# A change to a kernel

A Trainium2 kernel in raw Bass. Each change is traced through the code before it is run; then its result is given, and at the end why.

## The inputs

From the reference program:

~~~python
kernel_name = 'mk_decoder_postln_d1_seqx_r8_f8f59e'
~~~

The reference program's inputs, by name, type and shape:

~~~text
x: float32 [16, 100, 128]
ctx_1024: float32 [16, 1444, 128]
fside_Bx16_0: float32 [16, 16]
L0_attn_g_norm: float32 [128]
L0_attn_w_qkv: float32 [128, 384]
L0_attn_b_qkv: float32 [384]
L0_attn_w_proj: float32 [128, 128]
L0_attn_b_proj: float32 [128]
L0_xattn_ln1_w: float32 [128]
L0_xattn_ln1_b: float32 [128]
L0_xattn_ln2_w: float32 [128]
L0_xattn_ln2_b: float32 [128]
L0_xattn_Wq: float32 [128, 1024]
L0_xattn_Wkv: float32 [128, 2048]
L0_xattn_Wout: float32 [1024, 128]
L0_ffn_w_q: float32 [128, 2048]
L0_ffn_bn_gamma: float32 [2048]
L0_ffn_bn_beta: float32 [2048]
L0_ffn_keys: float32 [8, 32, 2, 128]
L0_ffn_down_embed: float32 [1024, 128]
L0_ffn_up_embed: float32 [1024, 128]
~~~

## The kernel

This version passes the check below. Parts that the changes do not touch are left out, as marked.

~~~python
from contextlib import ExitStack
import concourse.bass as bass
from concourse import mybir
F32 = mybir.dt.float32
F16 = mybir.dt.float16
BF16 = mybir.dt.bfloat16
U32 = mybir.dt.uint32
ALU = mybir.AluOpType
ACT = mybir.ActivationFunctionType
AX_X = mybir.AxisListType.X
P = 128
B, S, D = 16, 100, 128
NT = B * S
G = 4
NG = B // G
T = 1444
TF = T // P
TR = T - TF * P
NTILE = TF + 1
H, DH = 16, 64
HQ = H * S
PW = NTILE * P
# ... lines 23 to 26 left out
ATT_SCALE = LN3 / float(D) ** 0.5
# ... lines 28 to 32 left out
def front(nc, a, m, ps):
    with ExitStack() as ctx:
        def sb(name, shape, dt=F32):
            return ctx.enter_context(nc.sbuf_tensor(name, shape, dt))
# ... lines 37 to 59 left out
        var2, rstd2, shift2 = (sb(n, [S, NG, 2, G]) for n in ("var2", "rstd2", "shift2"))
        wk_t, wq_t, wv_t, wout = (sb(n, [DH, H, D]) for n in ("wk_t", "wq_t", "wv_t", "wout"))
        wk_d, ksum = sb("wk_d", [D, H, DH]), sb("ksum", [D, H])
        prod = sb("prod", [D, H, D])
# ... lines 64 to 66 left out
        cx = m["context"]
        w2h, sc1, kb, x1 = m["w2h"], m["sc1"], m["kb"], m["x1"]
        qa_hi, qa_lo, ln_hi, ln_lo = m["qa_hi"], m["qa_lo"], m["ln_hi"], m["ln_lo"]
        ld_x = [sem(f"ld_x{c}") for c in range(NG)]
# ... lines 71 to 81 left out
        prod_ps, prod_done, qa_ps, qa_hi_done, qa_lo_done = (sem(n) for n in ("prod_ps", "prod_done", "qa_ps", "qa_hi_done", "qa_lo_done"))
        wvo_ps, wvo_done, w2_ps = sem("wvo_ps"), sem("wvo_done"), sem("w2_ps")
        ksum_done, kb_ps, kbar_done = sem("ksum_done"), sem("kb_ps"), sem("kbar_done")
        block = ctx.enter_context(nc.Block())
        def bank(k, parts, shape):
            names = " ".join("abc"[: len(shape)])
            n = 1
            for s in shape:
                n *= s
            v = ps[0:parts, k, 0:n]
            if len(shape) == 1:
                return v
            return v.rearrange(f"p ({names}) -> p {names}", **dict(zip("abc", shape)))
        def of(c):
            return slice(c * G, (c + 1) * G)
# ... lines 97 to 100 left out
        first, second = Batch(None, 0), Batch(None, 1)
# ... lines 102 to 104 left out
        def _(sp):
            def tokens_in(c):
                sp.dma_start(x_tok[:, of(c), :], a["x"].rearrange("b s d -> s b d")[:, of(c), :]).then_inc(ld_x[c], 16)
# ... lines 108 to 113 left out
            context_load(sp, cx, a, first)
# ... lines 115 to 119 left out
            sp.dma_start(wv_t[:, :, :], a["wv_t"]).then_inc(ld_v, 16)
            sp.dma_start(wout[:, :, :], a["wout_t"]).then_inc(ld_v, 16)
            context_load(sp, cx, a, second)
            sp.dma_start(side[:, :, :].rearrange("p b h -> p (b h)"),
                         a["fside_Bx16_0"].rearrange("b h -> (b h)").rearrange("(a n) -> a n", a=1).to_broadcast([D, B * H])).then_inc(ld_side, 16)
            context_turned(sp, cx, first, 0)
            context_turned(sp, cx, first, 1)
        @block.gpsimd
        def _(pool):
            def tokens_rstd(c):
                pool.wait_ge(square_chain, 3 * c + 3)
                pool.tensor_tensor(out=rr[:, of(c)], in0=ms[:, of(c)], in1=nhalf[0:S, 0:G], op=ALU.pow).then_inc(rr_done, 1)
            def norm_rstd(c):
                pool.wait_ge(stats_chain, 4 * c + 4)
                pool.tensor_tensor(out=rstd2[:, c, :, :].rearrange("s r b -> s (r b)"), in0=var2[:, c, :, :].rearrange("s r b -> s (r b)"),
                                   in1=nhalf[0:S, 0:2 * G], op=ALU.pow).then_inc(rstd_done, 1)
# ... lines 136 to 140 left out
            context_init(pool, cx)
# ... lines 142 to 144 left out
            for c in range(NG):
                tokens_rstd(c)
            pool.wait_ge(const_chain, 3)
            pool.wait_ge(ld_w, LD_W)
            pool.tensor_scalar(fold_k[:, :], ident[:, :], w1_col[:, 0:1], None, ALU.mult).then_inc(fold_done, 1)
            pool.wait_ge(fold_done, 1)
            pool.tensor_scalar(fold_k[0:1, 1:D], w1_col[0:1, 0:1].to_broadcast([1, D - 1]), -1.0, None, ALU.mult).then_inc(fold_done, 1)
            pool.memset(fold_k[:, 0:1], 0.0).then_inc(fold_done, 1)
            pool.wait_ge(fold_done, 3)
            pool.tensor_copy(fold_v[:, :], fold_k[:, :]).then_inc(fold_done, 1)
# ... lines 155 to 166 stand in the diff
                act.wait_ge(rr_done, c + 1)
                for b in range(c * G, (c + 1) * G):
                    ins = act.activation(xr[:, b, :], x_tok[:, b, :], ACT.Identity, scale=rr[:, b:b + 1])
                ins.then_inc(xr_done, 1)
            def hT_out(c):
                act.wait_ge(hT_ps, c + 1)
                act.activation(hT[:, tok(c)], bank(c, D, (G * S,)), ACT.Identity, scale=g_col[:, 0:1]).then_inc(hT_done, 1)
            def v_out(c):
                act.wait_ge(v_ps, c + 1)
                act.activation(v_sb[:, of(c), :], bank(c, S, (G, D)), ACT.Copy).then_inc(v_done, 1)
            def exponents(c):
                act.wait_ge(max_chain, 2 * c + 2)
                for j in range(G):
                    b = c * G + j
                    act.activation(prob[:, b, :], bank(c, S, (G, S))[:, j, :], ACT.Exp, bias=nb[:, b:b + 1],
                                   scale=ATT_SCALE, accum_out=rs[:, b:b + 1]).then_inc(exp_done, 1)
            def probT_out(c):
                act.wait_ge(pT_ps, c + 1)
                act.activation(probT[:, of(c), :], bank(c, S, (G, S)), ACT.Copy).then_inc(pT_done, 1)
            def oT_out(c):
                act.wait_ge(o_ps, c + 1)
                act.activation(oT[:, tok(c)], bank(c, D, (G * S,)), ACT.Identity, bias=b_qkv[:, 2:3]).then_inc(o_done, 1)
            def twice_normed(c):
                act.wait_ge(shift_done, c + 1)
                for j in range(G):
                    ins = act.activation(xn[:, c * G + j, :], z[:, c * G + j, :], ACT.Identity,
                                         bias=shift2[:, c, 1, j:j + 1], scale=rstd2[:, c, 1, j:j + 1])
                ins.then_inc(xn_done, 1)
            def once_normed(c):
                for j in range(G):
                    act.activation(x1[:, c * G + j, :], z[:, c * G + j, :], ACT.Identity,
                                   bias=shift2[:, c, 0, j:j + 1], scale=rstd2[:, c, 0, j:j + 1])
            def queries_hi(c):
                act.wait_ge(ln_done, c + 1)
                act.activation(ln_hi[:, tok(c)], lnT[:, tok(c)], ACT.Copy).then_inc(ln_split, 1)
            def prod_out(k):
                act.wait_ge(prod_ps, k + 1)
                act.activation(prod[:, of(k), :], bank(4 + k, D, (4, D)), ACT.Copy).then_inc(prod_done, 1)
            def qa_hi_out(k):
                act.wait_ge(qa_ps, k + 1)
                act.activation(qa_hi[:, of(k), :], bank(4 + k, D, (4, D)), ACT.Copy, scale=QA).then_inc(qa_hi_done, 1)
            for c in range(NG):
                tokens_scaled(c)
                if c == 0:
                    act.wait_ge(ld_w, LD_W)
# ... lines 212 to 253 stand in the diff
            for k in range(NG):
                act.wait_ge(w2_ps, k + 1)
                act.activation(w2h[:, of(k), 0:D], bank(4 + k, D, (4, D)), ACT.Copy)
        @block.vector
        def _(dve):
            def squares(c):
                dve.wait_ge(ld_x[c], 16)
                if c:
                    dve.wait_ge(square_chain, 3 * c)
                dve.tensor_tensor(out=sq[:, :, :], in0=x_tok[:, of(c), :], in1=x_tok[:, of(c), :], op=ALU.mult).then_inc(square_chain, 1)
                dve.wait_ge(square_chain, 3 * c + 1)
                dve.tensor_reduce(ms[:, of(c)], sq[:, :, :], AX_X, ALU.add).then_inc(square_chain, 1)
                dve.wait_ge(square_chain, 3 * c + 2)
                dve.tensor_scalar(ms[:, of(c)], ms[:, of(c)], 1.0 / D, EPS_RMS, ALU.mult, ALU.add).then_inc(square_chain, 1)
            def doubled(c):
                dve.scalar_tensor_tensor(out=z[:, of(c), :], in0=x_tok[:, of(c), :], scalar=2.0, in1=wide(bp_row[:, :], G),
                                         op0=ALU.mult, op1=ALU.add).then_inc(x2b_done, 1)
            def rotated(c, n):
                dst = (qT, kT)[n]
                dve.wait_ge(qk_ps, 2 * c + n + 1)
                if c or n:
                    dve.wait_ge(qk_done, 2 * c + n)
                dve.scalar_tensor_tensor(out=rot_a[:, :, :], in0=bank(4 + 2 * n, D, (G, S)), scalar=b_qkv[:, n:n + 1],
                                         in1=wide(cos_t, G), op0=ALU.add, op1=ALU.mult).then_inc(rot_done, 1)
                dve.scalar_tensor_tensor(out=rot_b[:, :, :], in0=bank(5 + 2 * n, D, (G, S)), scalar=b_swap[:, n:n + 1],
                                         in1=wide(sin_t, G), op0=ALU.add, op1=ALU.mult).then_inc(rot_done, 1)
                dve.wait_ge(rot_done, 4 * c + 2 * n + 2)
                dve.tensor_tensor(out=dst[:, tok(c)].rearrange("d (a s) -> d a s", a=G),
                                  in0=rot_a[:, :, :], in1=rot_b[:, :, :], op=ALU.add).then_inc(qk_done, 1)
            def maxima(c):
                dve.wait_ge(sc_ps, c + 1)
                dve.tensor_reduce(mx[:, of(c)], bank(c, S, (G, S)), AX_X, ALU.max).then_inc(max_chain, 1)
                dve.wait_ge(max_chain, 2 * c + 1)
                dve.tensor_scalar(nb[:, of(c)], mx[:, of(c)], -ATT_SCALE, None, ALU.mult).then_inc(max_chain, 1)
            def weights(c):
                dve.wait_ge(exp_done, (c + 1) * G)
                dve.reciprocal(rc[:, of(c)], rs[:, of(c)]).then_inc(prob_chain, 1)
                dve.wait_ge(prob_chain, 2 * c + 1)
                dve.tensor_tensor(out=prob[:, of(c), :], in0=prob[:, of(c), :],
                                  in1=rc[:, of(c)].rearrange("s (b a) -> s b a", a=1).to_broadcast([S, G, S]),
                                  op=ALU.mult).then_inc(prob_chain, 1)
            def stats(c):
                dve.wait_ge(y_ps, c + 1)
                dve.wait_ge(x2b_done, c + 1)
                dve.tensor_tensor(out=z[:, of(c), :], in0=bank(c, S, (G, D)), in1=z[:, of(c), :], op=ALU.add).then_inc(stats_chain, 1)
                dve.wait_ge(stats_chain, 4 * c + 1)
                for j in range(G):
                    ins = dve.bn_stats(bst[:, c * G + j, :], z[:, c * G + j, :])
                ins.then_inc(stats_chain, 1)
                dve.wait_ge(stats_chain, 4 * c + 2)
                for j in range(G):
                    ins = dve.bn_aggr(mv[:, c * G + j, :], bst[:, c * G + j, :])
                ins.then_inc(stats_chain, 1)
                dve.wait_ge(stats_chain, 4 * c + 3)
                dve.tensor_scalar(var2[:, c, 0, :], mv[:, of(c), 1], EPS, None, ALU.add)
                dve.tensor_scalar(var2[:, c, 1, :], mv[:, of(c), 1], 1.0 + EPS, EPS * EPS, ALU.mult, ALU.add).then_inc(stats_chain, 1)
            def shifts(c):
                dve.wait_ge(rstd_done, c + 1)
                for r in range(2):
                    ins = dve.scalar_tensor_tensor(out=shift2[:, c, r, :], in0=mv[:, of(c), 0], scalar=-1.0, in1=rstd2[:, c, r, :],
                                                   op0=ALU.mult, op1=ALU.mult)
                ins.then_inc(shift_done, 1)
            def queries_out(c):
                dve.wait_ge(ln_ps, c + 1)
                dve.tensor_scalar(lnT[:, tok(c)], bank(c, D, (G * S,)), w2_col[:, 0:1], b2_col[:, 0:1],
                                  ALU.mult, ALU.add).then_inc(ln_done, 1)
            def queries_lo(c):
                dve.wait_ge(ln_split, c + 1)
                dve.tensor_tensor(out=ln_lo[:, tok(c)], in0=lnT[:, tok(c)], in1=ln_hi[:, tok(c)], op=ALU.subtract)
            def qa_lo_out(k):
                dve.wait_ge(qa_hi_done, k + 1)
                dve.scalar_tensor_tensor(out=qa_lo[:, of(k), :], in0=bank(4 + k, D, (4, D)), scalar=QA, in1=qa_hi[:, of(k), :],
                                         op0=ALU.mult, op1=ALU.subtract).then_inc(qa_lo_done, 1)
# ... lines 327 to 331 left out
            rotated(0, 0)
            rotated(0, 1)
            dve.wait_ge(ld_late, LD_LATE)
            doubled(0)
            doubled(1)
            dve.wait_ge(cx.init_done, 3)
            for part in range(4):
                context_stats(dve, cx, first, part)
# ... lines 340 to 386 stand in the diff
            dve.tensor_tensor(out=kb[:, :, :], in0=side[:, :, :],
                              in1=kbar[:, :].rearrange("d (a h) -> d a h", a=1).to_broadcast([D, B, H]), op=ALU.mult)
        @block.tensor
        def _(pe):
            def turned_x(c):
                pe.wait_ge(xr_done, c + 1)
                for j in range(G):
                    last = pe.transpose(bank(c, D, (G, S))[:, j, :], xr[:, c * G + j, :], ident[0:S, 0:S])
                last.then_inc(hT_ps, 1)
            def queries_keys(c, n):
                pe.wait_ge(hT_done, c + 1)
                if c:
                    pe.wait_ge(qk_done, 2 * (c - 1) + n + 1)
                pe.matmul(bank(4 + 2 * n, D, (G * S,)), w_qkv[:, n * D:(n + 1) * D], hT[:, tok(c)], start=True, stop=True)
                pe.matmul(bank(5 + 2 * n, D, (G * S,)), w_swap[:, n * D:(n + 1) * D], hT[:, tok(c)], start=True, stop=True).then_inc(qk_ps, 1)
            def values(c):
                pe.wait_ge(hT_done, c + 1)
                for j in range(G):
                    b = c * G + j
                    last = pe.matmul(bank(c, S, (G, D))[:, j, :], hT[:, b * S:(b + 1) * S], w_qkv[:, 2 * D:3 * D], start=True, stop=True)
                last.then_inc(v_ps, 1)
            def scores(c):
                pe.wait_ge(qk_done, 2 * (c + 1))
                pe.wait_ge(v_done, c + 1)
                for j in range(G):
                    bs = slice((c * G + j) * S, (c * G + j + 1) * S)
                    last = pe.matmul(bank(c, S, (G, S))[:, j, :], qT[:, bs], kT[:, bs], start=True, stop=True)
                last.then_inc(sc_ps, 1)
            def prob_turned(c):
                pe.wait_ge(prob_chain, 2 * c + 2)
                for j in range(G):
                    last = pe.transpose(bank(c, S, (G, S))[:, j, :], prob[:, c * G + j, :], ident[0:S, 0:S])
                last.then_inc(pT_ps, 1)
            def weighted(c):
                pe.wait_ge(pT_done, c + 1)
                for j in range(G):
                    b = c * G + j
                    last = pe.matmul(bank(c, D, (G, S))[:, j, :], v_sb[:, b, :], probT[:, b, :], start=True, stop=True)
                last.then_inc(o_ps, 1)
            def projected(c):
                pe.wait_ge(o_done, c + 1)
                for j in range(G):
                    b = c * G + j
                    last = pe.matmul(bank(c, S, (G, D))[:, j, :], oT[:, b * S:(b + 1) * S], w_proj[:, :], start=True, stop=True)
                last.then_inc(y_ps, 1)
            def ln_turned(c):
                pe.wait_ge(xn_done, c + 1)
                for j in range(G):
                    last = pe.transpose(bank(c, D, (G, S))[:, j, :], xn[:, c * G + j, :], ident[0:S, 0:S])
                last.then_inc(ln_ps, 1)
            def keys_with_queries(k):
                pe.wait_ge(qk_done, 2 * NG - 1 if k < 2 else 2 * NG)
                for j in range(4):
                    h = 4 * k + j
                    last = pe.matmul(bank(4 + k, D, (4, D))[:, j, :], wk_t[:, h, :], wq_t[:, h, :], start=True, stop=True)
                last.then_inc(prod_ps, 1)
            def keys_folded(k):
                pe.wait_ge(prod_done, k + 1)
# ... lines 445 to 450 stand in the diff
            queries_keys(0, 0)
            turned_x(1)
# ... lines 453 to 504 stand in the diff
            pe.wait_ge(wvo_done, NG)
            for k in range(NG):
                pe.matmul(bank(4 + k, D, (4 * D,)), fold_v[:, :], prod[:, of(k), :].rearrange("d h n -> d (h n)"), start=True, stop=True).then_inc(w2_ps, 1)
class Batch:
    def __init__(self, i, off):
        self.i, self.off = i, off
    def val(self, coef, const):
        v = coef * self.off + const
        return v if self.i is None else self.i * (2 * coef) + v
    def next(self, n=1):
        return Batch(self.i, self.off + n)
    def is_last(self):
        return self.i is None and self.off == B - 1
    @property
    def par(self):
        return self.off % 2
    def index(self):
        return self.val(1, 0)
class Context:
    def __init__(self, sb, sem):
        self.raw = [sb(f"raw{i}", [P, NTILE, D]) for i in range(2)]
        self.cst = sb("cst", [P, NTILE, 6])
        self.cmv = [sb(f"cmv{i}", [P, NTILE, 2]) for i in range(2)]
        self.cve = sb("cve", [P, NTILE])
        self.crs = [sb(f"crs{i}", [P, NTILE]) for i in range(2)]
        self.xh = sb("xh", [P, NTILE, D])
        self.xa_hi = [sb(f"xa_hi{i}", [P, NTILE, D], F16) for i in range(2)]
# ... lines 532 to 538 stand in the diff
        self.ctx_ld = [sem(f"ctx_ld{i}") for i in range(2)]
        self.init_done, self.ctx_stat, self.ctx_rstd, self.xh_done = (sem(n) for n in ("init_done", "ctx_stat", "ctx_rstd", "xh_done"))
        self.xa_hi_done, self.xa_lo_done = sem("xa_hi_done"), sem("xa_lo_done")
        self.xa_mix_done, self.rows_done = sem("xa_mix_done"), sem("rows_done")
        self.pv_done = sem("pv_done")
        self.dve_waited = sem("dve_waited")
def context_init(pool, c):
    pool.memset(c.xh[:, :, :], 1.0).then_inc(c.init_done, 1)
    for i in range(2):
        pool.memset(c.cmv[i][:, :, :], 1.0).then_inc(c.init_done, 1)
# ... lines 549 to 553 left out
def context_load(sp, c, a, bt):
    src = a["ctx_1024"][bass.ds(bt.index(), 1), :, :].rearrange("a t d -> (a t) d")
    sp.dma_start(c.raw[bt.par][:, 0:TF, :],
                 src[0:TF * P, :].rearrange("(p j) d -> p j d", j=TF)).then_inc(c.ctx_ld[bt.par], 16)
    for k in range(COPIES):
        sp.dma_start(c.raw[bt.par][k * TR:(k + 1) * TR, TF, :], src[TF * P:T, :]).then_inc(c.ctx_ld[bt.par], 16)
def context_stats(dve, c, bt, part):
    if part == 0:
        dve.wait_ge(c.ctx_ld[bt.par], bt.val(8 * (1 + COPIES), 16 * (1 + COPIES) - 8 * (1 + COPIES) * bt.par))
        if bt.off >= 2:
            dve.wait_ge(c.xh_done, bt.val(1, -1))
            dve.wait_ge(c.ctx_rstd, bt.val(1, 0))
    if part < 3:
        for n in range(4 * part, 4 * part + 4):
            r = rows_of(n)
            ins = dve.bn_stats(c.cst[0:r, n, :], c.raw[bt.par][0:r, n, :])
        if part == 2:
            ins.then_inc(c.ctx_stat, 1)
    else:
        dve.wait_ge(c.ctx_stat, bt.val(3, 1))
        dve.sem_inc(c.dve_waited, 1)
        for n in range(NTILE):
            r = rows_of(n)
            ins = dve.bn_aggr(c.cmv[bt.par][0:r, n, :], c.cst[0:r, n, :])
        ins.then_inc(c.ctx_stat, 1)
        dve.wait_ge(c.ctx_stat, bt.val(3, 2))
        if bt.off >= 1:
            dve.wait_ge(c.ctx_rstd, bt.val(1, 0))
        dve.tensor_scalar(c.cve[:, :], c.cmv[bt.par][:, :, 1], EPS, None, ALU.add).then_inc(c.ctx_stat, 1)
def context_rstd(pool, c, nhalf, bt):
    pool.wait_ge(c.ctx_stat, bt.val(3, 3))
    if bt.off >= 2:
        pool.wait_ge(c.xh_done, bt.val(1, -1))
    pool.tensor_tensor(out=c.crs[bt.par][:, :], in0=c.cve[:, :], in1=nhalf[:, 0:NTILE], op=ALU.pow).then_inc(c.ctx_rstd, 1)
def context_norm(dve, c, bt, part):
    if part == 0:
        dve.wait_ge(c.ctx_rstd, bt.val(1, 1))
        if bt.off >= 1:
            dve.wait_ge(c.xa_lo_done, bt.val(1, 0))
            dve.wait_ge(c.xa_mix_done, bt.val(1, 0))
    for n in range(4 * part, 4 * part + 4):
        r = rows_of(n)
        ins = dve.tensor_scalar(c.xh[0:r, n, 1:D], c.raw[bt.par][0:r, n, 1:D], c.cmv[bt.par][0:r, n, 0:1],
                                c.crs[bt.par][0:r, n:n + 1], ALU.subtract, ALU.mult)
    if part == 2:
# ... lines 599 to 616 stand in the diff
    sp.dma_start_transpose(dst[bt.par][:, :].rearrange("d (n q) -> d n q", q=P),
                           src[bt.par][:, :, :].rearrange("q n d -> q (n d)")).then_inc(c.xT_ld, 16)
def context_hi(act, c, bt):
    act.wait_ge(c.xh_done, bt.val(1, 1))
    if bt.off >= 2:
        act.wait_ge(c.pv_done, NM * (bt.off - 1))
    act.activation(c.xa_hi[bt.par][:, :, :], c.xh[:, :, :], ACT.Copy).then_inc(c.xa_hi_done, 1)
def context_mix(dve, c, bt):
    dve.wait_ge(c.xa_hi_done, bt.val(1, 1))
    if bt.off >= 2:
        dve.wait_ge(c.pv_done, NM * (bt.off - 1))
    dve.scalar_tensor_tensor(out=c.xa_mix[bt.par][:, :], in0=c.xa_hi[bt.par][:, TF, :], scalar=c.lo_rows[:, 0:1],
                             in1=c.xh[:, TF, :], op0=ALU.mult, op1=ALU.add).then_inc(c.xa_mix_done, 1)
def context_lo(pool, c, bt):
    pool.wait_ge(c.xa_hi_done, bt.val(1, 1))
    if bt.off >= 2:
        pool.wait_ge(c.pv_done, NM * (bt.off - 1))
    pool.tensor_tensor(out=c.xa_lo[bt.par][:, :, :], in0=c.xh[:, :, :], in1=c.xa_hi[bt.par][:, :, :],
                       op=ALU.subtract).then_inc(c.xa_lo_done, 1)
# ... lines 636 to 639 left out
E_BUF, P_BUF, N_BUF = 2, 3, 4
# ... lines 641 to 682 left out
def cross(nc, a, m, ps):
    with ExitStack() as ctx:
        def sb(name, shape, dt=F32):
            return ctx.enter_context(nc.sbuf_tensor(name, shape, dt))
# ... lines 687 to 695 left out
        nmax, bias = sb("nmax", [P, N_BUF]), sb("bias", [P, N_BUF])
# ... lines 697 to 703 left out
        cx = m["context"]
        xa_mix, xT_hi, xT_lo, xT_ld = cx.xa_mix, cx.xT_hi, cx.xT_lo, cx.xT_ld
        xa_hi, xa_lo, xh_done, xa_hi_done, xa_lo_done, pv_done, dve_waited = (
            cx.xa_hi, cx.xa_lo, cx.xh_done, cx.xa_hi_done, cx.xa_lo_done, cx.pv_done, cx.dve_waited)
# ... lines 708 to 723 left out
        def _(sp):
            def turn_context(b, half):
                if b >= 2:
                    sp.wait_ge(s_rdy, NM * (b - 1))
                context_turned(sp, cx, Batch(None, b), half)
# ... lines 729 to 741 left out
            sp.wait_ge(xh_done, 1)
            context_load(sp, cx, a, Batch(None, 2))
            sp.wait_ge(pad_done, P_BUF)
            for t in range(ALL_TILES):
# ... lines 746 to 748 left out
                if i == 0 and b + 3 < B:
                    sp.wait_ge(xh_done, b + 2)
                    context_load(sp, cx, a, Batch(None, b + 3))
# ... lines 752 to 756 left out
        def _(pool):
# ... lines 758 to 762 left out
            def queries_lo(b, g):
                cols = slice(g * 4 * S, (g + 1) * 4 * S)
                pool.wait_ge(q_hi_done, 4 * b + g + 1)
                if b >= 2:
                    pool.wait_ge(s_rdy, NM * (b - 1))
                pool.tensor_tensor(out=q_lo[b % 2][:, cols], in0=q32[:, cols], in1=q_hi[b % 2][:, cols],
                                   op=ALU.subtract).then_inc(q_lo_done, 1)
# ... lines 770 to 787 left out
            queries_lo(0, 0)
            for t in range(ALL_TILES + DRAIN):
# ... lines 790 to 795 left out
                for kind, of, g in jobs_of(t):
                    if kind == "q":
                        queries_lo(of, g)
                    elif g == len(Y_SLOTS) - 1:
                        y_rstd_pow(of)
# ... lines 801 to 804 left out
                if i == 8 and b + 2 < B:
                    context_rstd(pool, cx, nhalf, Batch(None, b + 2))
                if i in NORM_SLOTS and b + 2 < B:
                    context_norm(pool, cx, Batch(None, b + 2), NORM_SLOTS.index(i))
                if i == 5 and more:
                    context_lo(pool, cx, Batch(None, b + 1))
        @block.scalar
        def _(act):
            def exponent(t):
# ... lines 814 to 818 left out
                act.activation(e32[t % E_BUF][rows, :], score_banks(t)[rows, 0:T], ACT.Exp,
                               bias=bias[rows, t % N_BUF:t % N_BUF + 1]).then_inc(e_done, 1)
            def high_half(t):
# ... lines 822 to 825 left out
                act.activation(p[t % P_BUF][rows, 0:TF * P], e32[t % E_BUF][rows, 0:TF * P], ACT.Copy).then_inc(hi_done, 1)
# ... lines 827 to 829 left out
                act.activation(p[t % P_BUF][rows, TF * P:TF * P + 2 * TR].rearrange("q (c k) -> q c k", c=2),
                               e32[t % E_BUF][rows, TF * P:T].rearrange("q (c k) -> q c k", c=1).to_broadcast([n, 2, TR]),
                               ACT.Copy).then_inc(again_hi, 1)
            def take_values(t):
# ... lines 834 to 838 left out
                act.activation(uT[:, cols], ps[:, 6, 0:cols.stop - cols.start], ACT.Copy).then_inc(u_done, 1)
            def take_queries(b, g):
# ... lines 841 to 844 left out
                for j in range(4):
                    h = 4 * g + j
                    ins = act.activation(q32[:, h * S:(h + 1) * S], job_bank[:, j * S:(j + 1) * S], ACT.Identity,
                                         bias=kb_cur[:, h:h + 1], scale=sc_cur[:, h:h + 1])
                ins.then_inc(q_taken, 1)
            def queries_hi(b, g):
                cols = slice(g * 4 * S, (g + 1) * 4 * S)
                if b >= 2:
                    act.wait_ge(s_rdy, NM * (b - 1))
                act.wait_ge(q_taken, 4 * b + g + 1)
# ... lines 855 to 861 stand in the diff
                if 0 <= v < ALL_TILES and group_end(v):
                    take_values(v)
                if t < ALL_TILES:
                    exponent(t)
                asked = [j for j in jobs_of(t) if j[0] == "q"]
                for _, of, g in asked:
                    take_queries(of, g)
                if t < ALL_TILES:
                    high_half(t)
                for _, of, g in asked:
                    queries_hi(of, g)
                if i == 4 and b + 1 < B:
                    context_hi(act, cx, Batch(None, b + 1))
        @block.vector
        def _(dve):
            def maximum(t):
# ... lines 878 to 883 left out
                dve.tensor_scalar(bias[rows, k:k + 1], nmax[rows, k:k + 1], HEADROOM, None, ALU.add).then_inc(bias_done, 1)
# ... lines 885 to 912 left out
                    dve.wait_ge(y_taken, len(Y_SLOTS) * (b + 1))
                    dve.bn_stats(yst[:, :], acc[:, :]).then_inc(y_norm, 1)
                    dve.wait_ge(y_norm, 4 * b + 1)
                    dve.sem_inc(dve_waited, 1)
                    dve.bn_aggr(ymv[:, :], yst[:, :]).then_inc(y_norm, 1)
                    dve.wait_ge(y_norm, 4 * b + 2)
                    dve.tensor_scalar(yve[:, :], ymv[:, 1:2], EPS, None, ALU.add).then_inc(y_norm, 1)
# ... lines 920 to 925 stand in the diff
                    maximum(t)
                if 0 < t <= ALL_TILES and (t - 1) % NM not in POOL_LO:
                    low_half(t - 1)
                for kind, of, g in jobs_of(t):
                    if kind == "Y":
                        take_heads(of, g)
                if i in STAT_SLOTS and b + 2 < B:
                    context_stats(dve, cx, Batch(None, b + 2), STAT_SLOTS.index(i))
                if i == 6 and b + 1 < B:
                    context_mix(dve, cx, Batch(None, b + 1))
# ... lines 936 to 938 left out
        def _(pe):
# ... lines 940 to 957 left out
            def scores(t):
# ... lines 959 to 974 left out
            def values(t):
# ... lines 976 to 981 left out
                if i == 0:
                    pe.wait_ge(cx.xa_mix_done, b + 1)
# ... lines 984 to 994 left out
            for t in range(ALL_TILES + DRAIN):
                if t < ALL_TILES:
                    scores(t)
# ... lines 998 to 1007 left out
def ffn(nc, a, m, ps, out):
    with ExitStack() as ctx, ExitStack() as early:
        def sb(name, shape, dt=F32, until=ctx):
            return until.enter_context(nc.sbuf_tensor(name, shape, dt))
# ... lines 1012 to 1110 left out
        def _(pool):
# ... lines 1112 to 1141 left out
            def norm_rstd(i):
                nh, w = step_shape(i)
                pool.wait_ge(z_done, 3 * i + 3)
                pool.tensor_tensor(out=frs[0:w, 0:nh], in0=fve[0:w, 0:nh], in1=nhalf[0:w, 0:nh], op=ALU.pow).then_inc(z_rstd, 1)
            for i in range(NSTEP):
# ... lines 1147 to 1149 left out
                if i >= 2:
                    norm_rstd(i - 2)
            norm_rstd(NSTEP - 2)
            norm_rstd(NSTEP - 1)
        @block.scalar
        def _(act):
            def turned_out(k):
                act.wait_ge(x2T_ps, k + 1)
                act.activation(x2T[:, group(k)], ps[:, 7, 0:G * S], ACT.Copy).then_inc(x2T_done, 1)
            turned_out(0)
            act.wait_ge(cov_ps, 1)
            act.activation(cov[:, :], ps[:, 0, 0:D], ACT.Copy, scale=1.0 / NT).then_inc(cov_done, 1)
            def wide_rows(k):
                es = slice(k * P // 4, (k + 1) * P // 4)
                act.activation(iota_w[:, es, :], iota_f[:, es].rearrange("p (e a) -> p e a", a=1).to_broadcast([P, P // 4, P]),
                               ACT.Copy).then_inc(wide_act, 1)
# ... lines 1166 to 1168 left out
            act.activation(sim_c[0:1, :], ps[0:1, 6, :], ACT.Copy).then_inc(simc_hi, 1)
            def first_out(p):
                act.wait_ge(first_ps, p + 1)
                act.activation(simb[:, :, key_half(p), :].rearrange("s a n k -> s a (n k)"),
                               ps[:, 2 * p:2 * p + 2, 0:HALF_SIM], ACT.Copy).then_inc(first_done, 1)
            def weights_out(p):
                act.wait_ge(simw_ps, p + 1)
                act.activation(sim_w[:, sim_half(p)], ps[:, 4 + p, 0:HALF_SIM], ACT.Copy).then_inc(simw_done, 1)
            weights_out(0)
            act.wait_ge(simc_rest, 4)
            act.activation(sim_c[32:33, :], c_part[0:1, 0, :], ACT.Copy)
            act.activation(sim_c[64:65, :], c_part[0:1, 1, :], ACT.Copy).then_inc(simc_done, 1)
# ... lines 1181 to 1183 left out
            for k in range(1, NG):
                turned_out(k)
            wide_rows(3)
            def sims_out(i):
# ... lines 1188 to 1190 left out
                act.activation(simb[0:w, 0:nh, :, :].rearrange("s a n k -> s a (n k)"), ps[0:w, 0:nh, :], ACT.Copy).then_inc(sim_done, 1)
# ... lines 1192 to 1199 left out
            def picks(i):
                nh, w = step_shape(i)
                act.wait_ge(pick, 7 * i + 1)
                act.activation(idxw[0:w, 0:nh * NB, :, :],
                               idxf[0:w, 0:nh, :, :].rearrange("s a n (j c) -> s (a n) j c", c=1).to_broadcast([w, nh * NB, K8, K8]),
                               ACT.Copy).then_inc(wide_idx, 1)
            def last_norm(i):
# ... lines 1207 to 1210 left out
                for hf in range(nh):
                    ins = act.activation(ost[0:w, hf, :], ps[0:w, 7, hf * D:(hf + 1) * D], ACT.Identity,
                                         bias=fnm[0:w, hf:hf + 1], scale=frs[0:w, hf:hf + 1])
                ins.then_inc(o_done, 1)
            for i in range(NSTEP):
# ... lines 1216 to 1229 left out
                act.activation(rT[0:j, 0:w], ps[0:j, 4, 0:w], ACT.Copy).then_inc(selT_done, 1)
                act.activation(cT[0:j, 0:w], ps[0:j, 4, P:P + w], ACT.Identity, bias=off8[0:j, 0:1]).then_inc(selT_done, 1)
                act.activation(w_hi[0:j, 0:w], ps[0:j, 4, 2 * P:2 * P + w], ACT.Copy).then_inc(selT_done, 1)
# ... lines 1233 to 1235 left out
        def _(dve):
            dve.tensor_tensor(out=total[:, :], in0=x2sum[:, :], in1=x2[:, B - 1, :], op=ALU.add).then_inc(total_done, 1)
            dve.wait_ge(mean_ps, 1)
            for k in range(NG):
# ... lines 1240 to 1302 left out
            def norm_stats(i, part):
                nh, w = step_shape(i)
                if part == 0:
# ... lines 1306 to 1308 left out
                elif part == 1:
# ... lines 1310 to 1324 left out
            def step(i):
# ... lines 1326 to 1360 left out
                if i == 0:
                    for k in range(1, NG):
# ... lines 1363 to 1459 left out
        def _(pe):
# ... lines 1461 to 1508 left out
            def sims(i):
                nh, w = step_shape(i)
                if i == 1:
                    pe.wait_ge(xcT_done, NG)
# ... lines 1513 to 1578 left out
def decoder(nc, a, out):
    with ExitStack() as whole, ExitStack() as part:
        def sb(name, shape, dt=F32, until=whole):
            return until.enter_context(nc.sbuf_tensor(name, shape, dt))
# ... lines 1583 to 1593 left out
        m["context"] = Context(lambda name, shape, dt=F32: sb(name, shape, dt, part), lambda name: whole.enter_context(nc.semaphore(name)))
# ... lines 1595 to 1636 left out
~~~

## The check

Each version is built for the chip and then run in the instruction-level simulator with its race detector on. The run must end, and the outputs must be finite and agree with the reference within bounds. A version can fail by a data race, a semaphore race, a deadlock, NaN or inf, wrong values, a read of memory that it has not written, or a refusal by the build. The simulator fills memory that was never written with NaN and refuses most reads of bytes that still belong to an earlier tile.

## Change 1, to the kernel above

~~~diff
--- before.py
+++ after.py
@@ -155,12 +155,12 @@
             pool.wait_ge(fold_done, 4)
             pool.tensor_copy(fold_v[:, 0:1], b1_col[:, 0:1]).then_inc(fold_done, 1)
             context_rstd(pool, cx, nhalf, first)
+            context_lo(pool, cx, first)
             norm_rstd(0)
-            context_lo(pool, cx, first)
             norm_rstd(1)
             norm_rstd(2)
+            norm_rstd(3)
             context_rstd(pool, cx, nhalf, second)
-            norm_rstd(3)
         @block.scalar
         def _(act):
             def tokens_scaled(c):
@@ -212,42 +212,47 @@
                 hT_out(c)
             v_out(0)
             exponents(0)
+            v_out(1)
             probT_out(0)
-            v_out(1)
             oT_out(0)
-            context_norm_act(act, cx, first)
+            context_norm_act(act, cx, first, 0)
             exponents(1)
+            context_norm_act(act, cx, first, 1)
+            v_out(2)
+            probT_out(1)
+            oT_out(1)
+            context_norm_act(act, cx, first, 2)
+            exponents(2)
+            context_hi(act, cx, first)
+            v_out(3)
+            probT_out(2)
+            oT_out(2)
             twice_normed(0)
-            context_hi(act, cx, first)
-            probT_out(1)
-            v_out(2)
-            oT_out(1)
+            exponents(3)
             once_normed(0)
-            exponents(2)
-            twice_normed(1)
-            queries_hi(0)
-            probT_out(2)
-            v_out(3)
-            oT_out(2)
-            once_normed(1)
-            exponents(3)
             prod_out(0)
             prod_out(1)
-            twice_normed(2)
-            queries_hi(1)
             probT_out(3)
+            queries_hi(0)
+            twice_normed(1)
             prod_out(2)
             oT_out(3)
             prod_out(3)
-            for k in range(NG):
-                qa_hi_out(k)
+            once_normed(1)
+            qa_hi_out(0)
+            qa_hi_out(1)
+            queries_hi(1)
+            twice_normed(2)
+            qa_hi_out(2)
+            qa_hi_out(3)
+            act.wait_ge(wvo_ps, 1)
+            act.activation(prod[:, of(0), :], bank(4, D, (4, D)), ACT.Copy).then_inc(wvo_done, 1)
             queries_hi(2)
             twice_normed(3)
-            for k in range(2):
-                act.wait_ge(wvo_ps, k + 1)
-                act.activation(prod[:, of(k), :], bank(4 + k, D, (4, D)), ACT.Copy).then_inc(wvo_done, 1)
+            act.wait_ge(wvo_ps, 2)
+            act.activation(prod[:, of(1), :], bank(5, D, (4, D)), ACT.Copy).then_inc(wvo_done, 1)
+            once_normed(2)
             queries_hi(3)
-            once_normed(2)
             once_normed(3)
             act.wait_ge(kb_ps, 1)
             act.activation(kbar[:, :], bank(0, D, (H,)), ACT.Copy, scale=DH ** -0.5).then_inc(kbar_done, 1)
@@ -340,47 +345,48 @@
             maxima(0)
             rotated(1, 0)
             weights(0)
+            rotated(1, 1)
             context_shift(dve, cx, first)
-            rotated(1, 1)
             doubled(2)
             doubled(3)
-            stats(0)
             maxima(1)
             rotated(2, 0)
-            shifts(0)
             weights(1)
             rotated(2, 1)
-            queries_out(0)
-            stats(1)
+            stats(0)
             maxima(2)
             rotated(3, 0)
-            shifts(1)
             weights(2)
             rotated(3, 1)
+            shifts(0)
+            stats(1)
+            maxima(3)
+            context_mix(dve, cx, first)
+            queries_out(0)
+            weights(3)
+            shifts(1)
+            stats(2)
             queries_lo(0)
             queries_out(1)
-            context_mix(dve, cx, first)
-            stats(2)
-            maxima(3)
             dve.wait_ge(ld_k, LD_K)
             dve.tensor_reduce(ksum[:, :], wk_d[:, :, :], AX_X, ALU.add).then_inc(ksum_done, 1)
             shifts(2)
-            weights(3)
+            qa_lo_out(0)
             queries_lo(1)
+            stats(3)
+            qa_lo_out(1)
             queries_out(2)
-            stats(3)
+            qa_lo_out(2)
+            shifts(3)
+            qa_lo_out(3)
+            queries_lo(2)
             for part in range(4):
                 context_stats(dve, cx, second, part)
-            for k in range(NG):
-                qa_lo_out(k)
-            shifts(3)
-            queries_lo(2)
             for k in range(2, NG):
                 dve.wait_ge(wvo_ps, k + 1)
                 dve.tensor_copy(prod[:, of(k), :], bank(4 + k, D, (4, D))).then_inc(wvo_done, 1)
             queries_out(3)
             queries_lo(3)
-            context_shift(dve, cx, second)
             dve.wait_ge(ld_side, 16)
             dve.tensor_scalar(sc1[:, :, :], side[:, :, :], 1.0, 1.0 / QA_SCALE, ALU.add, ALU.mult)
             dve.wait_ge(kbar_done, 1)
@@ -445,6 +451,11 @@
                 for j in range(4):
                     last = pe.matmul(bank(4 + k, D, (4, D))[:, j, :], prod[:, 4 * k + j, :], fold_k[:, :], start=True, stop=True)
                 last.then_inc(qa_ps, 1)
+            def values_with_out(k):
+                pe.wait_ge(qa_lo_done, k + 1)
+                for j in range(4):
+                    last = pe.matmul(bank(4 + k, D, (4, D))[:, j, :], wv_t[:, 4 * k + j, :], wout[:, 4 * k + j, :], start=True, stop=True)
+                last.then_inc(wvo_ps, 1)
             pe.wait_ge(const_chain, 3)
             turned_x(0)
             pe.wait_ge(ld_w, LD_W)
@@ -453,52 +464,49 @@
             queries_keys(0, 1)
             turned_x(2)
             values(0)
+            turned_x(3)
             queries_keys(1, 0)
-            turned_x(3)
             scores(0)
             queries_keys(1, 1)
             values(1)
             prob_turned(0)
+            queries_keys(2, 0)
             weighted(0)
-            queries_keys(2, 0)
+            scores(1)
             pe.wait_ge(ld_late, LD_LATE)
             projected(0)
-            scores(1)
             queries_keys(2, 1)
             values(2)
             prob_turned(1)
-            ln_turned(0)
+            queries_keys(3, 0)
             weighted(1)
-            queries_keys(3, 0)
+            scores(2)
             projected(1)
-            scores(2)
             queries_keys(3, 1)
             values(3)
             prob_turned(2)
-            ln_turned(1)
-            weighted(2)
             pe.wait_ge(ld_k, LD_K)
             keys_with_queries(0)
-            projected(2)
+            weighted(2)
             scores(3)
             keys_with_queries(1)
+            projected(2)
+            ln_turned(0)
             keys_with_queries(2)
+            prob_turned(3)
             keys_with_queries(3)
-            prob_turned(3)
-            ln_turned(2)
+            weighted(3)
+            ln_turned(1)
             pe.wait_ge(fold_done, 5)
             keys_folded(0)
-            weighted(3)
+            projected(3)
             keys_folded(1)
             keys_folded(2)
-            projected(3)
             keys_folded(3)
+            ln_turned(2)
             pe.wait_ge(ld_v, LD_V)
             for k in range(NG):
-                pe.wait_ge(qa_lo_done, k + 1)
-                for j in range(4):
-                    last = pe.matmul(bank(4 + k, D, (4, D))[:, j, :], wv_t[:, 4 * k + j, :], wout[:, 4 * k + j, :], start=True, stop=True)
-                last.then_inc(wvo_ps, 1)
+                values_with_out(k)
             ln_turned(3)
             pe.wait_ge(ksum_done, 1)
             pe.matmul(bank(0, D, (H,)), fold_k[:, :], ksum[:, :], start=True, stop=True).then_inc(kb_ps, 1)
@@ -532,7 +540,7 @@
         self.xa_lo = [sb(f"xa_lo{i}", [P, NTILE, D], F16) for i in range(2)]
         self.xa_mix = [sb(f"xa_mix{i}", [P, D], F16) for i in range(2)]
         self.lo_rows = sb("lo_rows", [P, 1])
-        self.crn = [sb(f"crn{i}", [P, NTILE]) for i in range(2)]
+        self.crn = sb("crn", [P, NTILE])
         self.xT_hi = [sb(f"xT_hi{i}", [D, PW], F16) for i in range(2)]
         self.xT_lo = [sb(f"xT_lo{i}", [D, PW], F16) for i in range(2)]
         self.crn_done, self.xT_ld = sem("crn_done"), sem("xT_ld")
@@ -599,18 +607,17 @@
         ins.then_inc(c.xh_done, 1)
 def context_shift(dve, c, bt):
     dve.wait_ge(c.ctx_rstd, bt.val(1, 1))
-    dve.scalar_tensor_tensor(out=c.crn[bt.par][:, :], in0=c.cmv[bt.par][:, :, 0], scalar=-1.0, in1=c.crs[bt.par][:, :],
+    dve.scalar_tensor_tensor(out=c.crn[:, :], in0=c.cmv[bt.par][:, :, 0], scalar=-1.0, in1=c.crs[bt.par][:, :],
                              op0=ALU.mult, op1=ALU.mult).then_inc(c.crn_done, 1)
-def context_norm_act(act, c, bt):
-    act.wait_ge(c.crn_done, bt.val(1, 1))
-    if bt.off >= 1:
-        act.wait_ge(c.xa_lo_done, bt.val(1, 0))
-        act.wait_ge(c.xa_mix_done, bt.val(1, 0))
-    for n in range(NTILE):
+def context_norm_act(act, c, bt, part):
+    if part == 0:
+        act.wait_ge(c.crn_done, bt.val(1, 1))
+    for n in range(4 * part, 4 * part + 4):
         r = rows_of(n)
         ins = act.activation(c.xh[0:r, n, 1:D], c.raw[bt.par][0:r, n, 1:D], ACT.Identity,
-                             bias=c.crn[bt.par][0:r, n:n + 1], scale=c.crs[bt.par][0:r, n:n + 1])
-    ins.then_inc(c.xh_done, 1)
+                             bias=c.crn[0:r, n:n + 1], scale=c.crs[bt.par][0:r, n:n + 1])
+    if part == 2:
+        ins.then_inc(c.xh_done, 1)
 def context_turned(sp, c, bt, half):
     sp.wait_ge((c.xa_hi_done, c.xa_lo_done)[half], bt.val(1, 1))
     dst, src = ((c.xT_hi, c.xa_hi), (c.xT_lo, c.xa_lo))[half]
@@ -855,7 +862,6 @@
                 act.activation(q_hi[b % 2][:, cols], q32[:, cols], ACT.Copy).then_inc(q_hi_done, 1)
             take_queries(0, 0)
             queries_hi(0, 0)
-            context_norm_act(act, cx, Batch(None, 1))
             for t in range(ALL_TILES + DRAIN):
                 b, i = divmod(t, NM)
                 v = t - LAG
@@ -920,6 +926,8 @@
             def layer_norm(b):
                 dve.wait_ge(y_rstd, b + 1)
                 dve.tensor_scalar(x2[:, b, :], acc[:, :], ymv[:, 0:1], yrs[:, 0:1], ALU.subtract, ALU.mult).then_inc(y_norm, 1)
+            for part in range(3):
+                context_norm(dve, cx, Batch(None, 1), part)
             for t in range(ALL_TILES + DRAIN):
                 b, i = divmod(t, NM)
                 if t < ALL_TILES:
~~~

### Trace

1. Hunks in order.
 - Pool: `context_lo(first)` moves before `norm_rstd(0)`, and `norm_rstd(3)` before `context_rstd(second)`.
 - ACT in front: new order; the norm is split into parts 0, 1, 2; `qa_hi_out` and the two `wvo` copies are interleaved with other work.
 - DVE in front: new order; `context_shift(second)` is removed.
 - PE: `values_with_out` is a helper; transposes, scores and foldings are reordered in banks 0-7.
 - Context: `crn` becomes one tensor. `context_norm_act` loses its `off >= 1` waits.
 - Cross: ACT's norm of batch 1 is removed, and DVE runs `context_norm` parts 0-2 before its loop.

2. First trips, run as a deadlock check. PE: `turned_x(3)`, `queries_keys(1,0)` (hT_done 2, qk_done 1), then `scores(0)` (qk_done 2, v_done 1). DVE does `rotated(0,0)`, `rotated(0,1)`, context_stats, then `maxima(0)`. ACT does `v_out(0)`, then `exponents(0)` at max_chain 2. `rotated(1,0)` needs qk_ps 3, issued before `scores(0)`. `weights(0)` needs exp_done 4. `rotated(1,1)` needs qk_ps 4, from `queries_keys(1,1)`, which waits only for qk_done 2. `v_out(1)` now precedes `probT_out(0)`, matching PE's `values(1)`, `prob_turned(0)`. All of these can proceed.

3. Does `context_norm_act(first, 0)` stall ACT in a ring? It waits for crn_done 1. DVE's `context_shift` follows `rotated(1,1)` and waits for ctx_rstd 1. Pool gives that after `ctx_stat` 3, before its `context_lo`. Nothing there needs ACT beyond `exponents(0)` and the hT copies. No ring.

4. Middle trip.
 - PE: `queries_keys(2,0)` (qk_done 3), `weighted(0)` (pT_done 1), `scores(1)` (qk_done 4, v_done 2), `projected(0)` (o_done 1).
 - DVE: `maxima(1)`, `rotated(2,0)`, `weights(1)` (exp_done 8), `rotated(2,1)` (qk_ps 6), `stats(0)` (y_ps 1), `maxima(2)`.
 - ACT: `exponents(1)`, part 1, `v_out(2)`, `probT_out(1)` (prob_chain 4 on PE), `oT_out(1)`. The last needs `weighted(1)` behind `queries_keys(3,0)`, which wants qk_done 5, from `rotated(2,0)`. That rotation comes before `weights(1)`.
 - `scores(2)` wants qk_done 6 and v_done 3, both available.

5. Pool now sits in `context_lo(first)` before `norm_rstd(0)`. Can `shifts(0)` on DVE starve what Pool waits for? `context_lo` waits for xa_hi_done 1, from ACT's `context_hi(first)` after `exponents(2)`, which needs max_chain 6. `maxima(2)` stands before `shifts(0)` on DVE, as do `weights(2)` and `rotated(3,1)`. ACT reaches `context_hi` without any shift, since `twice_normed(0)` is later. Pool then gives rstd_done 1.

6. `maxima(3)` needs sc_ps 4. PE gets there through `projected(1)`, `queries_keys(3,1)` (qk_done 6), `values(3)`, `prob_turned(2)` (prob_chain 6), `keys_with_queries(0)` (qk_done 7), `weighted(2)` (pT_done 3), then `scores(3)` (qk_done 8, v_done 4). ACT's `v_out(3)` and `probT_out(2)` precede `twice_normed(0)`. `queries_out(0)` now precedes `weights(3)` on DVE: it needs ln_ps 1, so PE must pass `projected(2)` (o_done 3) and `ln_turned(0)` (xn_done 1), both before `prob_turned(3)`. ACT does `oT_out(2)`, `twice_normed(0)` beforehand. The order holds.

7. Last trips. `exponents(3)` gives exp_done 16, so `weights(3)` gives prob_chain 8 and PE's `prob_turned(3)` runs. ACT's `twice_normed(1)` needs `shifts(1)`, which follows `weights(3)` and needs `norm_rstd(1)`. `ln_turned(1)` needs xn_done 2, before `prod_out(2)` on ACT; `weighted(3)` needs only pT_done 4. `keys_folded(3)` needs prod_done 4, given after `oT_out(3)`. DVE `queries_lo(1)` needs ln_split 2: ACT issues `queries_hi(1)` after `qa_hi_out(1)`, and `queries_out(1)` is already done. `queries_out(2)` needs `twice_normed(2)`, which follows `shifts(2)`. ACT's wait for wvo_ps 1 needs `qa_lo_out(0)`, already issued before `stats(3)`, and PE past `ln_turned(2)`, xn_done 3. `queries_lo(2)` needs ln_split 3, set after that wait. `queries_hi(3)` needs `queries_out(3)`, which needs xn_done 4 and PE past `values_with_out(3)`; `qa_lo_out(3)` is earlier on DVE. No cycle.

8. PSUM banks 0-3: each step of chain c waits for the reader of the previous content (hT_done, v_done, prob_chain after exp_done, pT_done, o_done, xn_done after stats). The kb matmul overwrites bank 0 after `ln_turned(3)`. Was `queries_out(0)` finished? xn_done 4 comes from ACT after `queries_hi(0)`, which waited for ln_done 1. Ordered.

9. Banks 4-7: `keys_with_queries(0)` and (1) take banks 4, 5 at qk_done 7, after `rotated(3,0)` read them; (2) and (3) wait for 8. `keys_folded(k)` waits for prod_done k+1, `values_with_out(k)` for qa_lo_done k+1, after both qa readers. The `prod` overwrites follow wvo_ps, behind `keys_folded(k)` on PE, whose MATMULs the Trainium skill (TensorE page) states complete in program order. The w2 matmuls wait for wvo_done 4, the total of both engines.

10. `once_normed(c)` has no wait. Its data come from `shift_done` c+1, waited for by `twice_normed(c)`. Each once follows its twice on ACT: 0, 1, 2 and 3 all do.

11. The split norm covers n 0-3, 4-7, 8-11. NTILE is 1444 // 128 + 1 = 12, so all tiles are written, and xh_done rises once, on the last. `context_hi` waits for that 1. The removed waits had `off >= 1`; the sole printed remaining caller is batch 0. `crn[:, :]` is written once, by `context_shift(first)`, before crn_done 1.

12. Batch 1 now normalises on DVE in cross. `context_norm` waits for ctx_rstd 2, xa_lo_done 1, xa_mix_done 1. Pool issued `context_rstd(second)` at the end of front; ctx_stat 6 comes from DVE's stats there, after ctx_ld[1] was waited for. `crs[1]`, `cmv[1]` and `raw[1]` are therefore written. Is `xh` still being read? The readers are ACT's hi, Pool's lo and DVE's mix: lo and mix are waited for directly, and hi is implied because lo waited for xa_hi_done 1. Closed. Column 0 stays 1.0, as the write covers 1:D.

13. Consumers in cross: `context_hi(1)` at i = 4 waits for xh_done 2, now raised by DVE. The load of batch 3 into raw[1] waits for `xh_done` b + 2 = 2; `context_rstd` of batch 3 also waits for 2 before overwriting `crs[1]`. Could Pool's norm of batch 2 raise xh_done out of turn? It waits for xa_lo_done 2, hence xa_hi_done 2, hence xh_done 2. The increments stay in sequence. DVE's three parts need nothing from cross's PE or ACT, so placing them before `maximum(0)` only delays it.

14. Operands: `context_norm` is tensor_scalar with two fp32 [P,1] scalars in SBUF, legal on DVE. `context_init`'s tail at 549-553 is left out, so any use of `crn` there cannot be judged. The `crn` tensors shrink by 48 bytes a partition.

15. No fault was found. The riskiest new access is DVE's write of `xh` for batch 1, closed by `dve.wait_ge(c.xa_lo_done, bt.val(1, 0))` with the xa_mix_done wait; next is the long reordering, where the run by hand found no cycle. A pass is forecast.

Verdict before the run: it passes the check (chance of passing: 88 in 100).

### Result

The version passed the check. It also gave the right result on a Trainium2 chip.

## Why change 1 passed

A near version deadlocked:

~~~text
DeadlockException: Deadlock detected!
simulate(): machine quiescent with 40 timeline(s) still parked — deadlock:
  core 0 I-2279: parked on SemWait { wait: SyncWait { sync_type: semaphore, id: 175, ant_name: Some("hi_done"), wait_mode: sem_ge_imm, wait_value: Some(5), wait_reg: None }, receive_overhead_ns: 8 }
  core 0 I-3244: parked on SemWait { wait: SyncWait { sync_type: semaphore, id: 180, ant_name: Some("pT_hi_ld1"), wait_mode: sem_ge_imm, wait_value: Some(16), wait_reg: None }, receive_overhead_ns: 4 }
[cut]
~~~

From that version to this one:

~~~diff
--- before.py
+++ after.py
@@ -927,4 +927,6 @@
                 dve.wait_ge(y_rstd, b + 1)
                 dve.tensor_scalar(x2[:, b, :], acc[:, :], ymv[:, 0:1], yrs[:, 0:1], ALU.subtract, ALU.mult).then_inc(y_norm, 1)
+            for part in range(3):
+                context_norm(dve, cx, Batch(None, 1), part)
             for t in range(ALL_TILES + DRAIN):
                 b, i = divmod(t, NM)
~~~

The easiest place to break was batch 1's normalisation. ACT's call is removed in the cross phase, so something else must raise `xh_done` from 1 to 2. DVE now does it before its loop with `context_norm(dve, cx, Batch(None, 1), part)`; part 2 increments `xh_done`. Its waits, ctx_rstd 2, xa_lo_done 1 and xa_mix_done 1, are met by work issued in the front phase, so it cannot wait on the loop it precedes.

The near version lacked only those two lines. With `xh_done` stuck at 1, SP at its first tile (b = 0) parks at `sp.wait_ge(xh_done, b + 2)`, that is 2. Pool's norm of batch 2 cannot supply it: that needs xa_lo_done 2, so `context_hi` of batch 1, which also needs xh_done 2.

The message shows waits for `pT_hi_ld1` 16 and `hi_done` 5. Likely SP, once parked, issues no later p transposes, and ACT's high halves stop when the P_BUF = 3 buffers are full; the lines that would show this are left out, and the printed part of the message does not name SP's wait.

The deciding rule comes from the code: a semaphore reaches a count only if some reachable instruction increments it. The kernel also gave the right result on the chip.

The trace in hindsight. Steps 12 and 13 decided it: DVE's waits are met by the front phase, and "now raised by DVE" names what keeps the load of batch 3 and `context_hi` from starving. The near version's deadlock fits that. Step 3 is false in "Nothing there needs ACT beyond `exponents(0)` and the hT copies": `rotated(1,1)` needs `queries_keys(1,1)`, which stands behind `scores(0)`, and that waits for v_done 1 from `v_out(0)`; the tokens scaled for xr_done are needed too. Both precede part 0 on ACT, so the conclusion stands. Step 2's "waits only for qk_done 2" is also too narrow: `queries_keys(1,1)` waits for hT_done 2 as well, which `queries_keys(1,0)` had already waited for, and it stands behind `scores(0)`. In step 6, "now precedes" is wrong as a change, since `queries_out(0)` stood before `weights(3)` in the old order too; the order given there holds. The counts in the other steps recount correctly. Step 14's doubt about the left-out tail of `context_init` is settled by the passing build and run.

To carry over. When a producer call is removed from one engine and waiters for its increment remain, check that its semaphore increment still happens elsewhere, on a queue that can reach it before every waiter, SP's load waits included, and that the new call's own waits are already satisfiable there.
